# A change to a kernel

A Trainium2 kernel in Tile. Each change is traced through the code before it is run; then its result is given, and at the end why.

## The reference

~~~python
import numpy as np
import jax
import jax.numpy as jnp
def _softmax(x, axis=-1):
    return jax.nn.softmax(x, axis=axis)
def _gelu(x):
    return jax.nn.gelu(x, approximate=True)
def _silu(x):
    return jax.nn.silu(x)
def _sigmoid(x):
    return jax.nn.sigmoid(x)
def _layernorm(x, axis=-1, eps=1e-5):
    m = jnp.mean(x, axis=axis, keepdims=True)
    v = jnp.var(x, axis=axis, keepdims=True)
    return (x - m) / jnp.sqrt(v + eps)
def _scatter_add(tgt, idx, src, axis=0):
    return tgt.at[idx].add(src)
def _segment_sum(src, seg, n):
    return jax.ops.segment_sum(src, seg, n)
kernel_name = 'mk_adj_resnorm_d1_adj_64_67bb22'
def setup_inputs(seed: int = 0):
    np.random.seed(seed)
    _w = jnp.asarray
    def _rec_inputs():
        import jax
        import jax.numpy as jnp
        _gk = jax.random.key(seed)
        x = -0.000929 + 1 * jax.random.normal(jax.random.fold_in(_gk, 1), (8, 2048, 64), jnp.float32)
        _w = (1.0 + jnp.arange(2048, dtype=jnp.float32)) ** -0.5
        _w = _w / _w.mean()
        _pij = jnp.clip(0.00390625 * _w[:, None] * _w[None, :], 0.0, 1.0)
        _a = jax.random.uniform(jax.random.fold_in(_gk, 2), (2048, 2048)) < _pij
        adj = _a.astype(jnp.int32)
        return x, adj
    x, adj = _rec_inputs()
    def _L0_gnn_setup():
        import jax, jax.numpy as jnp
        import numpy as np
        NEG = -1e+16
        LN_EPS = 1e-05
        def _gat_layer(h, mask, b):
            scores = jnp.einsum('...nd,...md->...nm', h, h)
            scores = jnp.where(mask, scores, NEG)
            attn = jax.nn.softmax(scores, axis=-1)
            return jnp.einsum('...nm,...md->...nd', attn, h) + b
        key = jax.random.key(seed)
        ks = jax.random.split(key, 6)
        B, N, C, H, D = (8, 2048, 64, 4, 64)
        x = jax.random.normal(ks[0], (B, N, C), dtype=jnp.float32)
        graph = jax.random.randint(ks[1], (N, N), 0, 2, dtype=jnp.int32)
        bnd_h = float(np.sqrt(6.0 / (C + D)))
        Wh = jax.random.uniform(ks[2], (H, D, C), jnp.float32, -bnd_h, bnd_h)
        bh = jnp.zeros((H, D), jnp.float32)
        bnd_o = float(np.sqrt(6.0 / (H * D + D)))
        Wo = jax.random.uniform(ks[3], (D, H * D), jnp.float32, -bnd_o, bnd_o)
        bo = jnp.zeros((D,), jnp.float32)
        gamma = jnp.ones((D,), jnp.float32)
        beta = jnp.zeros((D,), jnp.float32)
        return {'x': x, 'graph': graph, 'Wh': Wh, 'bh': bh, 'Wo': Wo, 'bo': bo, 'gamma': gamma, 'beta': beta}
    _L0_gnn_all = _L0_gnn_setup()
    _L0_gnn_in = {k: v for k, v in _L0_gnn_all.items() if k in ('Wh', 'bh', 'Wo', 'bo', 'gamma', 'beta', )}
    del _L0_gnn_all
    return {
        "x": x,
        "adj": adj,
        "L0_gnn_Wh": _L0_gnn_in["Wh"],
        "L0_gnn_bh": _L0_gnn_in["bh"],
        "L0_gnn_Wo": _L0_gnn_in["Wo"],
        "L0_gnn_bo": _L0_gnn_in["bo"],
        "L0_gnn_gamma": _L0_gnn_in["gamma"],
        "L0_gnn_beta": _L0_gnn_in["beta"],
    }
def reference(x, adj, L0_gnn_Wh, L0_gnn_bh, L0_gnn_Wo, L0_gnn_bo, L0_gnn_gamma, L0_gnn_beta):
    import jax
    import jax.numpy as jnp
    def _L0_gnn_ref(x, graph, Wh, bh, Wo, bo, gamma, beta):
        import jax, jax.numpy as jnp
        import numpy as np
        NEG = -1e+16
        LN_EPS = 1e-05
        def _gat_layer(h, mask, b):
            scores = jnp.einsum('...nd,...md->...nm', h, h)
            scores = jnp.where(mask, scores, NEG)
            attn = jax.nn.softmax(scores, axis=-1)
            return jnp.einsum('...nm,...md->...nd', attn, h) + b
        B, N, C = x.shape
        H, D, _ = Wh.shape
        mask = graph + jnp.eye(N, dtype=graph.dtype) > 0
        h = jnp.einsum('bnc,hdc->bhnd', x, Wh)
        out_h = _gat_layer(h, mask[None, None], bh[None, :, None, :])
        cat = jnp.transpose(out_h, (0, 2, 1, 3)).reshape(B, N, H * D)
        z = jax.nn.leaky_relu(cat, negative_slope=0.2)
        h2 = jnp.einsum('bnk,dk->bnd', z, Wo)
        out2 = _gat_layer(h2, mask[None], bo)
        z2 = jax.nn.leaky_relu(out2, negative_slope=0.2)
        mu = jnp.mean(z2, axis=-1, keepdims=True)
        var = jnp.mean(jnp.square(z2 - mu), axis=-1, keepdims=True)
        out = (z2 - mu) * jax.lax.rsqrt(var + LN_EPS) * gamma + beta
        return out
    x = _layernorm(x + _L0_gnn_ref(x, adj, L0_gnn_Wh, L0_gnn_bh, L0_gnn_Wo, L0_gnn_bo, L0_gnn_gamma, L0_gnn_beta), axis=-1)
    return x
~~~

## The kernel

This version passes the check below. Parts that the changes do not touch are left out, as marked.

~~~python
from contextlib import ExitStack
import math
import concourse.bass as bass
import concourse.tile as tile
from concourse import mybir
from concourse.masks import make_identity
from concourse._compat import with_exitstack
F32 = mybir.dt.float32
I32 = mybir.dt.int32
BF16 = mybir.dt.bfloat16
U8 = mybir.dt.uint8
U16 = mybir.dt.uint16
# ... lines 13 to 28 left out
def general_kernel(ctx: ExitStack, tc: tile.TileContext, x, adj, Wh, bh, Wo, bo, gamma, beta, out):
    nc = tc.nc
    B, N, C = x.shape
    H, D, _ = Wh.shape
    P = 128
    NB = N // P
    GI = 2
    GR = GI * P
    NG = NB // GI
# ... lines 38 to 72 left out
    def transpose_x(bp, st):
        xT[bp] = big.tile([P, N], F32, tag="xT", name=f"xT{bp}", bufs=2)
        for c in range(N // 512):
            p = bank(f"px{bp}_{c}")
# ... lines 77 to 99 left out
    hNs = [big.tile([P, NB, 3, D], F32, name=f"hN{k}") for k in range(2)]
    h2N = big.tile([P, NB, 3, D], F32, name="h2N")
# ... lines 102 to 112 left out
    class Unit:
# ... lines 114 to 117 left out
        def prepare(self):
# ... lines 119 to 127 left out
            for c in range(N // 512):
                p = bank(f"ph{n}_{c}")
# ... lines 130 to 132 left out
            for c in range(NB // 4):
                p = bank(f"pn{n}_{c}")
# ... lines 135 to 141 left out
        def scores(self, g, step):
# ... lines 143 to 145 left out
            if half == 0:
                if r not in bias:
                    load_mask(r)
                for j in range(2):
                    self.E[g, i, j] = (slot(F32, f"e{n}_{g}_{i}_{j}"),
                                       small.tile([P, 2], F32, tag="mx", name=f"mx{n}_{g}_{i}_{j}"))
            ps = [psum.tile([P, HALF], F32, tag="s", name=f"s{n}_{g}_{step}_{j}") for j in range(2)]
# ... lines 153 to 167 left out
        def values(self, g, between):
            n = self.n
            O = [psum.tile([P, GR], F32, tag=f"o{j}", name=f"o{n}_{g}_{j}", bufs=1) for j in range(2)]
            def turned(m):
                p = bank(f"pt{n}_{g}_{m}")
# ... lines 173 to 176 left out
                t = work.tile([P, 512], F32, tag="et", name=f"et{n}_{g}_{m}", bufs=2)
# ... lines 178 to 183 left out
            for m in range(NB):
# ... lines 185 to 188 left out
                ahead = turned(m + 1) if m + 1 < NB else None
                for j in range(2):
                    nc.tensor.matmul(O[j], self.hN[:, m, j:j + 2, :].rearrange("p a d -> p (a d)"),
                                     t[:, j * GR:(j + 1) * GR], start=(m == 0), stop=(m == NB - 1))
# ... lines 193 to 197 left out
            rz = work.tile([P, GR], F32, tag="rz", name=f"rz{n}_{g}")
            z = work.tile([P, GR], F32, tag="z", name=f"z{n}_{g}")
# ... lines 200 to 207 left out
        def project(self, g, z):
            p = bank(f"pp{self.n}_{g}")
# ... lines 210 to 224 left out
        def finish(self, g, z):
            n, K = self.n, 2 * GI
            p = bank(f"pf{n}_{g}")
# ... lines 228 to 232 left out
            y = work.tile([P, K, D], F32, tag="y", name=f"y{n}_{g}", bufs=2)
            def norm(src, tag):
                st = small.tile([P, 4, K], F32, tag="st", name=f"st{n}_{g}_{tag}", bufs=2)
                sq = work.tile([P, K, D], F32, tag="rz", name=f"sq{n}_{g}_{tag}")
# ... lines 237 to 292 left out
def fast_kernel(ctx: ExitStack, tc: tile.TileContext, x, adj, Wh, bh, Wo, bo, gamma, beta, out, flag):
    nc = tc.nc
    B, N, C = x.shape
    H, D, _ = Wh.shape
    P = 128
    NB = N // P
# ... lines 299 to 302 left out
    ROW = Q * PW
# ... lines 304 to 314 left out
    assert NS * SET == N - BASE and HUB % 4 == 0 and BASE <= HUB <= 64 and NS % S10 == 0 and (NS - ROT) % S10 == 0
# ... lines 316 to 332 left out
    dram = ctx.enter_context(tc.tile_pool(name="scratch", bufs=1, space=bass.MemoryType.DRAM))
# ... lines 334 to 340 left out
    def two(name, tag="s", **kw):
# ... lines 342 to 344 left out
    def rows_tile(name):
# ... lines 346 to 363 left out
    table1 = dram.tile([N, ROW], F32, name="table1")
# ... lines 365 to 374 left out
    maskh = const.tile([P, NB, HUB * H], U8, name="maskh")
# ... lines 376 to 383 left out
    def start_x(i):
        t = xrow[i] = rows_tile(f"x{i}")
# ... lines 386 to 388 left out
        runs = list(spans(i * P, P))
# ... lines 390 to 395 left out
    def save_x(i):
        nc.sync.dma_start(out=table1[i * P:(i + 1) * P, :], in_=xrow[i].rearrange("n q c -> n (q c)"))
# ... lines 398 to 448 left out
    def weights():
        pw = two("pw")
# ... lines 451 to 460 left out
    def more_weights():
        po = two("po")
# ... lines 463 to 497 left out
    def hub_mask(k):
        pm = two(f"pm{k}")[:, 0, :8 * HUB]
# ... lines 500 to 510 left out
    def hub_mask_sets(b0):
        pm = two(f"pms{b0}")[:, 0, :]
# ... lines 513 to 520 left out
    def hub_columns():
        py = two("pyh")
# ... lines 523 to 528 left out
    def turn_x(i):
        tp = two(f"px{i}")
        turn(tp[:, 0, :], xrow[i])
        nc.scalar.copy(xT[:, :, i * P:(i + 1) * P], tp[:, 0, :].rearrange("c (q n) -> c q n", q=Q))
    def hub_scores(i, lower):
        sps = [two(f"sh{i}_{t}") for t in range(2)]
# ... lines 535 to 556 left out
    def hub_values(i, t):
        for v in range(2):
            for k in range(2):
                for p in range(2):
                    for u in range(2):
                        c0 = (2 * p + k) * HW + (2 * v + u) * HV
                        nc.tensor.matmul(hubo[t][half(u), v, k * PO + p * K1:k * PO + (p + 1) * K1], hub_es[i % 2][t][:, c0:c0 + 64],
                                         xrow[i][:, 2 * t + k, sums(p)], start=(i == 0 and k == 0 and p == 0),
                                         stop=(i == NB - 1), skip_group_check=True)
# ... lines 566 to 620 left out
    def load_adj(r, t, m):
# ... lines 622 to 624 left out
        raw = early.tile([120, NCH], I32, tag="raw", name=f"raw{r}_{t}_{m}", bufs=3)
        nc.sync.dma_start(out=raw[ns:np_], in_=byset[1:, s0:s0 + ns, m * NCH:(m + 1) * NCH])
        (_, node, n), = firsts(s0, ns)
        nc.sync.dma_start(out=raw[:ns], in_=adj[node:node + n, m * NCH:(m + 1) * NCH])
        if m == 0:
            ahead[r, t] = early.tile([120, 2, HALFN + 80], BF16, tag="a", name=f"a{r}_{t}", bufs=5)
# ... lines 631 to 634 left out
        if m == 1:
# ... lines 636 to 638 left out
            for h in range(2):
# ... lines 640 to 647 left out
                assert c + w <= NS
# ... lines 649 to 659 left out
    def make_keys(r, t3, new):
        n = in_round[r]
        groups = [(t, min(S10, n - S10 * t)) for t in range(3 * t3, min(3 * t3 + 3, (n + S10 - 1) // S10))]
        pk = new(f"pk{r}_{t3}")
        for b in range(2):
            for i, (t, ns) in enumerate(groups):
                for h in range(2):
                    c = (2 * t3 + h) * 32
                    nc.tensor.matmul(pk[c:c + 32, b, :], powers_of(ns, t % 3), ahead[r, t][:ns * SET, h, b * 512:(b + 1) * 512],
                                     start=(i == 0), stop=False, tile_position=(0, c))
            for h in range(2):
                c = (2 * t3 + h) * 32
                nc.tensor.matmul(pk[c:c + 32, b, :], adds, number[:, h, b * 512:(b + 1) * 512],
                                 start=False, stop=True, tile_position=(0, c))
        part = slice(2 * t3 * 32, (2 * t3 + 2) * 32)
        keep_keys(keys[r % 2][part, :], pk[part], nc.vector.tensor_copy if r == 0 else nc.scalar.copy)
    def pick(r):
# ... lines 677 to 679 left out
        def top(src, dst, last):
            def job():
# ... lines 682 to 684 left out
            return job
# ... lines 686 to 699 left out
        runs = [(64 * k, s0 + w_r * k, min(w_r, n_r - w_r * k)) for k in range((n_r + w_r - 1) // w_r)]
        def slots():
            nc.vector.tensor_copy(over[:, 2 * r + 1:2 * r + 2], best[:, P - 1:P])
            pb = two(f"pb{r}")[:, 0, :] if r == 0 else bank[0]
# ... lines 704 to 710 left out
        slots.turns = True
        todo.append(slots)
        def members(a, b):
            def job():
# ... lines 715 to 721 left out
            return job
# ... lines 723 to 733 left out
    def gather(table, s, layer, new):
        t = rows[layer, s] = new(f"g{layer}_{s}")
        if layer == 1:
            s = set0(s // 2) + s % 2
        bound = {} if layer == 2 and place(s) < RING else dict(bounds_check=N - 1, oob_is_err=False)
        nc.gpsimd.indirect_dma_start(out=t.rearrange("n q c -> n (q c)"), out_offset=None, in_=table,
                                     in_offset=bass.IndirectOffsetOnAxis(ap=index[:, s:s + 1], axis=0), **bound)
    def own_rows(m):
        s0, w = quad(m)
        t = held["x", m] = work.tile([P, 2 * GM], F32, tag="xo", name=f"xo{m}", bufs=2)
        src = xT[:, :, BASE:].rearrange("c q (k s) -> c s q k", s=NS)[:, s0:s0 + w]
        nc.gpsimd.tensor_copy(t[:, :w * Q * SET].rearrange("c (s q k) -> c s q k", s=w, q=Q), src)
# ... lines 746 to 804 left out
        for hp in range(HP):
            for p in range(2):
                src = z[:, hp, :, p * 4 * SET:(p + 1) * 4 * SET].rearrange("k s (w n) -> k s w n", w=4)
                dst = ph[half(p), :].rearrange("k (w s n) -> k s w n", w=4, s=2)
                nc.tensor.matmul(dst, woT[:, hp, :], src, start=(hp == 0), stop=(hp == HP - 1))
    def keep_own(g, ph):
        t = held["own", g] = work.tile([P, GM], F32, tag="own", name=f"own{g}")
        nc.vector.tensor_copy(t, ph)
        nc.gpsimd.tensor_copy(own[:, :, set0(g) * SET:(set0(g) + 2) * SET].rearrange("c q (j n) -> c j q n", j=2),
                              t.rearrange("c (j q n) -> c j q n", j=2, q=Q))
    def second_rows(g, pr):
        nc.tensor.transpose(pr, held.pop(("own", g)), ident)
    def keep_rows(g, pr):
        r = rowts[g % 4]
        nc.vector.tensor_tensor(r[:GM, 1:1 + P], pr, bob[:GM].rearrange("n p d -> n (p d)"), OP.add)
        dst = table2[BASE:, :].rearrange("(n s) (q c) -> s q n c", s=NS, q=Q)
        for j in range(2):
            (nc.scalar if j and g >= NG - 2 else nc.sync).dma_start(out=dst[set0(g) + j], in_=r[j * Q * SET:(j + 1) * Q * SET])
    xbs = [early.tile([P, 8, D], F32, name="xb"), share[5][:, :8 * D].rearrange("p (b d) -> p b d", b=8)]
    table3 = dram.tile([NV + 1, P, 8 * D], F32, name="table3")
    def nodes(v, ap, tile):
        four = tile.rearrange("(t n) b d -> n t b d", n=32)
        for a in range(2):
            s = 8 * v + 4 * a
            w = min(4, NS - s)
            if w <= 0:
                continue
            for t in range(4):
                p0 = t * 32 + a * SET
                rest = ap[2 * (t % 2) + t // 2::4, BASE:, :].rearrange("f (k s) c -> k f s c", s=NS)[1:, :, s:s + w, :]
                yield (tile[p0 + 1:p0 + SET].rearrange("p (f w) c -> p f (w c)", f=2)[:, :, :w * D],
                       rest.rearrange("k f s c -> k f (s c)"))
            for s1, node, n in firsts(s, w):
                for t in range(2):
                    k0 = s1 - s
                    yield (four[a * SET][2 * t:2 * t + 2].rearrange("u (f w) c -> u f (w c)", f=2)[:, :, k0 * D:(k0 + n) * D],
                           ap.rearrange("(f u v) n c -> v u f (n c)", f=2, u=2)[t, :, :, node * D:(node + n) * D])
    def load_own(v):
        t = xbs[v % len(xbs)]
        if v == NV:
            for p in range(2):
                nc.sync.dma_start(out=t[p * 64:p * 64 + HUB, :Q], in_=x[p::2, :HUB, :].rearrange("q n c -> n q c"))
            return
        for dst, src in nodes(v, x, t):
            nc.sync.dma_start(out=dst, in_=src)
    def add_beta(v):
        t = xbs[v % len(xbs)]
        nc.vector.tensor_tensor(t, t, bet.unsqueeze(1).to_broadcast([P, 8, D]), OP.add)
        nc.sync.dma_start(out=table3[v], in_=t.rearrange("p b d -> p (b d)"))
    todo = {}
    def more(n):
        for _ in range(n):
            if pieces:
                load_adj(*pieces.pop(0))
    make_powers()
    nc.gpsimd.memset(over, 0.0)
    nc.gpsimd.memset(cand, 0.0)
    make_lows()
    more(2)
    turn_x(0)
    weights()
    hub_links()
    hub_columns()
    load_x(2)
    load_x(3)
    picks = []
    def some(n):
        for _ in range(n):
            if picks:
                picks.pop(0)()
    def turns():
        return bool(picks) and getattr(picks[0], "turns", False)
    hub_es = [es, [work.tile([P, 2, 512], F32, tag="xTg", name=f"eh{k}", bufs=3).rearrange("p a b -> p (a b)") for k in range(2)]]
    for e in es + hub_es[1]:
        nc.vector.memset(e[:, 4 * HW:964], 1.0)
    saved = 0
    LOOK = 5
    hubo += [two(f"oh{t}", "o") for t in range(2)]
    for i in range(NB):
        if ROWS <= i + 4 < NB:
# ... lines 885 to 901 stand in the diff
            load_parameters()
            nc.gpsimd.memset(rall[:, NG:, :], 1.0)
            nc.gpsimd.memset(rall2, 1.0)
            for k in range(SET):
                nc.gpsimd.memset(bits[:, k:k + 1], N << k)
            nc.gpsimd.memset(shifts[:, 2:3], EPS)
            nc.gpsimd.memset(ones, 1.0)
            for t in rowts + xbs[:1]:
                nc.gpsimd.memset(t, 1.0)
        lower = [i < 2 or i > 13 or i > 4 and t == 0 for t in range(2)]
        sp = hub_scores(i, lower)
        for t in range(2):
# ... lines 914 to 920 stand in the diff
            make_numbers()
        else:
            for t in range(2):
                hub_values(i - 1, t)
        if i == 1:
            hub_mask(1)
        if i + 2 < NB:
# ... lines 928 to 936 stand in the diff
        if i in (12, 13, 14):
            hub_mask_sets((i - 12) * 8)
    tp = two("t_0")
    for j in range(2):
        turn(tp[:, j, :], rows[1, j])
    held["T", 1, 0] = work.tile([P, 2, 512], F32, tag="xTg", name="xTg0", bufs=3)
    nc.scalar.copy(held["T", 1, 0], tp)
    for g in range(2):
        cat = two(f"cat_{g}")
        columns(g, cat)
        keep_columns(g, cat)
    for t in range(2):
        hub_values(NB - 1, t)
    assert saved == NB
    rest = [job for job in picks if getattr(job, "later", False)]
    for job in picks:
        if job not in rest:
            job()
    for t in range(2):
        hub_end(t)
    for e in es:
        nc.vector.memset(e[:, 16 * M:16 * M + 64 - M], 1.0)
    begin.close()
    psumk = ctx.enter_context(tc.tile_pool(name="psumk", reuse_waits="tile", bufs=1, space=bass.MemoryType.PSUM))
    bank = [psumk.tile([P, 512], F32, name=f"bank{k}") for k in range(2)]
    begin = ExitStack()
    psum1 = begin.enter_context(tc.tile_pool(name="psum1", reuse_waits="tile", bufs=1, space=bass.MemoryType.PSUM))
    def one(name, tag):
        return psum1.tile([P, 2, 512], F32, tag=tag, name=name)
    def late_two(name):
        return one(name, "S")
    NU = (NS + 3) // 4
    sets = [[NS - 1]] + [list(range(4 * u, 4 * u + 4)) for u in range(NU - 1)]
    assert NS % 8 == 1
    def side(u):
        return (u - 1) % 2 if u else 0
    bd = [t.rearrange("p (k q n) -> p k q n", k=4, q=Q) for t in (share[2][:, :512], share[2][:, 512:], share[4])]
    es2 = [t.rearrange("p (b k n) -> p b k n", b=2 * Q, k=4) for t in share[:2]]
    esh = [share[5][:, k * 488:(k + 1) * 488] for k in range(2)]
    ownb = share[3][:, :Q * 2 * HUB].rearrange("c (q p n) -> c q p n", q=Q, p=2)
    linked = maskh[:, 1:10, :].rearrange("p m n -> p (m n)")[:, :NS * SET].rearrange("p (s k) -> p s k", k=SET)
    def spread_own(u):
        w = len(sets[u])
        for p in range(2):
            src = own[half(p), :, sets[u][0] * SET:(sets[u][0] + w) * SET]
            nc.scalar.copy(bd[u % 3][half(p), :w, :, 16 * p:16 * p + SET], src.rearrange("c q (k n) -> c k q n", k=w))
    def clear_own():
        nc.vector.memset(ownb, 0.0)
        for p in range(2):
            nc.vector.tensor_copy(ownb[half(p), :, p, :], ownh[half(p)].rearrange("c t (k n) -> c (t k) n", k=2))
    def clear_ends():
        nc.vector.memset(es2[0][:, :, :, 2 * SET:], 1.0)
        nc.vector.memset(es2[0][:, :, :1, SET:2 * SET], 1.0)
    def link():
        for k in (slice(0, RING - 1), slice(NS - 1, NS)):
            nc.vector.tensor_scalar(index[:, k], index[:, k], N - 1, None, OP.bitwise_and)
        nc.vector.tensor_scalar(linked, mask.rearrange("p s (k h) -> p s k h", h=H)[:, :, :, 0], 0.0, None, OP.is_equal)
    W2 = D + 2
    hub_order = [NHB] + list(range(NHB))
    oh2 = bank[1]
    def hub_block(k, t):
        b = hub_order[k]
        rows["h", k] = t
        n = BASE if b == NHB else hub_sets(b)[1] * SET
        s0 = b * S10
        src = table2[:BASE, :] if b == NHB else table2[BASE:, :].rearrange("(k s) c -> s k c", s=NS)[s0:s0 + n // SET]
        nc.sync.dma_start(out=t.rearrange("n q c -> n (q c)")[:n], in_=src)
    def hub_scores2(k, sp):
        b = hub_order[k]
        n = BASE if b == NHB else hub_sets(b)[1] * SET
        held["sh", k] = sp
        for q in range(Q):
            if b == NHB:
                keys = ownh[:, q // 2, q % 2 * HUB:q % 2 * HUB + n]
            else:
                keys = own[:, q, b * S10 * SET:b * S10 * SET + n]
            nc.tensor.matmul(sp[:n, q * 2 * HUB:(q + 1) * 2 * HUB], keys, ownb[:, q, :, :].rearrange("c p n -> c (p n)"),
                             start=True, stop=True)
    def hub_lift2(k):
        b = hub_order[k]
# ... lines 1017 to 1046 left out
    picks = rest
# ... lines 1048 to 1050 left out
    for i in range(-3, NG + 3):
# ... lines 1052 to 1076 left out
        if 0 <= i + LOOK < NG and i > -3:
            for j in range(2):
                gather(table1, 2 * (i + LOOK) + j, 1, rows_tile)
        if NG - LOOK <= i < NG - 1:
            for j in range(2):
                k = 2 * (i - NG + LOOK) + j
                hub_block(k, rows_tile(f"gh{k}"))
        if i + 6 < NG and i % 2 == 0 and i >= -2:
            own_rows((i + 6) // 2)
# ... lines 1086 to 1093 left out
        if i >= 0:
            if turns():
                some(1)
            more(1)
            if todo3 and i == todo3[0][0]:
                r = todo3.pop(0)[1:]
                make_keys(*r, late_two)
                if r == (1, 1):
                    picks += pick(1)
                    done = 2 * FIRST
            if not picks:
                ready = done
            if not picks and not todo3 and done < NS:
                picks = pick(2)
                done = NS
            assert i + 1 + LOOK >= NG or set0(i + 1 + LOOK) + 1 < ready
# ... lines 1110 to 1136 left out
        for _ in range((2 if i < 22 or i % 2 else 1) if i >= 0 else 0):
            if not turns():
                some(1)
# ... lines 1140 to 1150 left out
    assert not picks and not pieces and not todo3 and done == NS and not ahead_of_second
# ... lines 1152 to 1165 left out
    def gathers(u):
        for s in sets[u]:
            gather(table2, s, 2, rows2)
# ... lines 1169 to 1208 left out
    def norm(name, i, vals, dens, nb, store, beside=False):
# ... lines 1210 to 1230 left out
        def mean(k):
            def job():
                nc.vector.tensor_reduce(st[:, k, :], y, AX.X, OP.add)
            return job
        def centre(k):
            def square():
                sqs[k] = late.tile([P, 8, D], F32, tag="sq", name=f"sq{k}_{name}", bufs=4)[:, :nb]
                nc.scalar.square(flat(sqs[k]), flat(y))
            def job():
                nc.vector.scalar_tensor_tensor(y, col(st[:, k, :]), -1.0 / D, y, OP.mult, OP.add)
                acts.append(square)
            return job
        def var(k):
# ... lines 1244 to 1250 left out
            def job():
                roots[k] = late.tile([P, 8], F32, tag="var", name=f"var{k}_{name}", bufs=6)[:, :nb]
                nc.vector.tensor_reduce(roots[k], sqs.pop(k), AX.X, OP.add)
                acts.append(root)
            return job
# ... lines 1256 to 1289 left out
    def work_on(u, t):
        for job in jobs.pop((u, t), ()):
            job()
# ... lines 1293 to 1318 left out
    for u in range(-3, NU + 6):
        if 0 <= u < NU:
# ... lines 1321 to 1328 left out
            if a == 1 or u == 0:
                parts = norm_sets((u - 1) // 2 if u else NV - 1, op)
                for job in parts[0][0]:
                    job()
# ... lines 1333 to 1347 left out
        for _ in range(2 if u == -3 else 1):
# ... lines 1349 to 1368 left out
    assert not jobs and not acts
# ... lines 1370 to 1400 left out
~~~

## The check

Each version is built for the chip and then run in the instruction-level simulator with its race detector on. The run must end, and the outputs must be finite and agree with the reference within bounds. A version can fail by a data race, a semaphore race, a deadlock, NaN or inf, wrong values, a read of memory that it has not written, or a refusal by the build. The simulator fills memory that was never written with NaN and refuses most reads of bytes that still belong to an earlier tile. Tile gives a tile its slot at its first write; tiles of one tag take their slots in the order in which the code first writes them, while other ready work may be reordered; a deadlock over slots is found when the kernel is built. The race detector takes semaphore waits and drains, with what follows from them, as order. Queue order serves between TensorE's matmuls and transposes, except in the row-tile case below; on another engine it does not order a compute instruction's write after an earlier compute instruction's read, whatever the distance. It also counts as data races, when nothing orders them, two engines on one PSUM bank and 32-partition quadrant, reads included; two matmuls from different row tiles of one tiling mode into one bank and quadrant; and two Pool instructions in which different Q7 cores both read or both write the same 16 partitions, the cores being counted from each operand's start partition. A wait on an engine's compute instruction covers its earlier compute instructions. Most reads of SBUF or PSUM bytes last written under another tensor's name are refused, padding included.

## Change 1, to the kernel above

~~~diff
--- before.py
+++ after.py
@@ -885,17 +885,18 @@
             start_x(i + 4)
         if i + 4 < NB:
             load_x(i + 4)
+        if i == NB - 2:
+            assert not any(getattr(job, "turns", False) for job in picks)
+            for j in range(2):
+                gather(table1, j, 1, rows_tile)
+            own_rows(0)
+            own_rows(1)
         if i == NB - 1:
-            assert not any(getattr(job, "turns", False) for job in picks)
-            for g in range(LOOK - 2):
-                for j in range(2):
-                    gather(table1, 2 * g + j, 1, rows_tile)
-                if g == 0:
-                    own_rows(0)
-                    own_rows(1)
+            for s in range(2, 2 * (LOOK - 2)):
+                gather(table1, s, 1, rows_tile)
         more(2 if i < 5 or i == NB - 1 else 1)
-        for _ in range(0 if i < 4 else 1 if i < 9 else 2):
-            if saved < min(i + 2, NB):
+        for _ in range(0 if i < 4 else 1 if i < 8 else 2):
+            if saved < min(i + (2 if i < 12 else 3), NB):
                 save_x(saved)
                 saved += 1
         if i == 9:
@@ -914,7 +915,7 @@
             hub_lift(i, t, sp[t], lower[t])
             if t == 0 and 9 <= i < 13:
                 hub_by_sets(i - 9)
-            some(2)
+            some(2 + t)
         if i == 0:
             turn_x(1)
             hub_mask(0)
@@ -928,9 +929,9 @@
             turn_x(i + 2)
         if i == 1:
             more_weights()
-        if i in (2, 4):
-            make_keys(0, (i - 2) // 2, two)
-            if i == 4:
+        if i in (2, 5):
+            make_keys(0, (i - 2) // 3, two)
+            if i == 5:
                 picks = pick(0)
         if i == 13:
             make_keys(1, 0, two)
~~~

### Trace

1. Hunks in order.
 - Hunk 1a: the gathers for sets 0 and 1, `own_rows(0)`, `own_rows(1)` and the `turns` assert move from `i == NB - 1` (15) to `i == NB - 2` (14). The gathers for s = 2..5 stay at 15. Touched: `table1`, `index`, the rows tag, `xT`, tag `xo`.
 - Hunk 1b: two saves per trip begin at i = 8 instead of 9, and the cap becomes i+3 from i = 12. Touched: `xrow`, `table1`.
 - Hunk 2: `some(2)` becomes `some(2 + t)`, so five jobs per trip instead of four.
 - Hunk 3: `make_keys(0, 1)` and `pick(0)` move from i = 4 to i = 5. Touched: tag `a`, `keys[0]`, one PSUM `two` tile.

2. Is `table1` whole when the first gather is traced? `gather(table1, j, 1, rows_tile)` may pick any row, and it now stands above the save loop of trip 14, so all 16 saves must be traced by the end of trip 13. By hand: i = 4..7 gives saved = 4. Trip 8 gives 6 (cap 10), 9 gives 8, 10 gives 10, 11 gives 12 (cap 13). Trip 12 has cap min(15,16) = 15 and gives 14. Trip 13 has cap 16 and gives 16. Under the old counts it would have been 15 here, so the altered save counts are what carries this move. The gathers come after every write of `table1`, and Tile follows the DRAM tile's accesses. The Trainium skill's DMA page says two DMAs on the same engines are not ordered and that the completion semaphore is needed; these dependences are what makes Tile emit that wait.

3. Are the rows being saved loaded by then? Trip 12 saves x12 and x13; trip 13 saves x14 and x15. `load_x(i + 4)` loads x15 at i = 11, above the save loop. x14 was loaded at i = 10. At trip 8, x4 and x5 were loaded at i = 0 and 1. Each save reads filled bytes. `assert saved == NB` holds with 16.

4. Can the save schedule hold up a row slot? `start_x(i + 4)` is reached before the saves of its trip, so slower saves would matter. Totals after each trip, old against new: 8: 5/6, 9: 7/8, 10: 9/10, 11: 11/12, 12: 13/14, 13: 15/16. The new count is never behind, so no release moves later on this account.

5. Could the moved gathers close a cycle over the rows tag? The order of first writes remains x0..x15, g0, g1, g2..g5. `ROWS` is in an omitted line. The old code at trip 15 wrote tile number 21 (g5), which needs tile 21-ROWS released. The new code still writes g5 at that place in trip 15. At trip 14 the furthest tile is g1, number 17, needing x(17-ROWS) released, four tiles older than what g5 demands one trip later. The last readers of x(k) are `hub_values(k)` in trip k+1 and `save_x(k)`, and all saves are traced by trip 13, so at trip 14 everything through x12 has its readers already traced. That needs only ROWS of at least 5, and `start_x(i + 4)`, coming before `hub_values(i - 1)`, already leans on at least six. At trip 15 the readers traced reach x13, as before. No reader of a needed tile stands behind the gather.

6. Has the index been produced? The assert and the gather both rest on how many jobs ran. Old: `pick(0)` is set late in trip 4, after that trip's `some` calls, and trips 5..14 have room for 4 each, giving room for 40 jobs before trip 15. New: it is set late in trip 5, and trips 6..13 have room for 2+3 = 5 each, which is room for 8 × 5 = 40 before trip 14. The counts agree exactly. The gathers for sets 0 and 1 see the index after the same room for 40 jobs as in the passing version, and the assert sees the same list. The gathers for s = 2..5 at trip 15 come after room for 45 jobs, more than the old 40. `range(2, 2 * (LOOK - 2))` = 2,3,4,5 equals 2g+j for g = 1,2.

7. Does any job now run before something it reads? Cumulative room for jobs after trip i, old 4(i-4) against new 5(i-5): trip 8: 16/15, trip 9: 20/20, trip 13: 36/40, trip 15: 44/50. The memsets of `bits`, `shifts`, `ones` and the others stand in one early block, above the jobs of their trip; its condition appears as `if i == 9:` in the diff context. Jobs through trip 8 fall from 16 to 15, so no job moves ahead of those memsets. From trip 10 jobs run earlier, when they are already done. The jobs that now run earlier could include ones marked `later`. The lines setting that mark are omitted. The printed `slots` takes `two(...)` when r == 0 and touches `bank` only otherwise, so the visible job has no need of the later PSUM pool.

8. `own_rows(0)` reads `xT[:, :, BASE:]` with stride NS. Could it meet unwritten columns? The last block is turned by `turn_x(i + 2)` with i = 13, that is `turn_x(15)`, at the bottom of trip 13. At the top of trip 14 all 16 blocks have been written. The destinations take the two `xo` buffers, for m = 0 and 1, with no third before the second phase. The operands are SBUF, legal for Pool.

9. `make_keys(0, 1)` a trip later: tag `a` has five slots. `load_adj` pieces: 2 before the loop, then 2 in each of trips 0..4, make 12 pieces, six tiles if each t has two pieces. Trip 5 adds one more, the seventh tile, which reuses the second tile's slot. That one was read by `make_keys(0, 0)` at trip 2. The tiles for t = 3..5 wait one trip more. The tenth tile is first written about trip 11 and wants the fifth's slot, free after trip 5. No slot wait points forward. `in_round` is omitted, but the later pieces come at one per trip.

10. PSUM tag `s`: the `two` tile of `make_keys` moves to the end of trip 5, after both `hub_lift` calls, and is drained by `keep_keys`. An extra job at t = 1 also comes after that trip's lifts. If that job is `slots`, its tile follows score tiles whose readers are already traced. The matmul groups, tile positions and output quadrants in `make_keys` are unchanged, so no new pair of row tiles meets in a bank.

11. The moved gathers write `rows[1, 0]` and `rows[1, 1]`, first read by `turn(tp[:, j, :], rows[1, j])` after the loop. The move widens their life, and no tile of that tag comes between them and g2 except in the same order. Any job of trip 14 that wrote `index` after the gathers would be a write after read on a tracked tile.

12. Weighing: the three moves fit together exactly, 16 saves and the room for 40 jobs both complete at the end of trip 13, and `xT` as well. The riskiest new access is the trip-14 gather from `table1`, closed by `if saved < min(i + (2 if i < 12 else 3), NB)`. What is left is the unseen `later` jobs and `ROWS`, neither of which shows a fault in printed lines. The forecast is that the version will pass.

Verdict before the run: it passes the check (chance of passing: 86 in 100).

### Result

The version passed the check. It also gave the right result on a Trainium2 chip.

## Why change 1 passed

A near version produced NaN or inf:

~~~text
NonfiniteError: table1_98 has 1560 nan elements, 2.7777777777777777% of the runs that the gather moves
~~~

From that version to this one:

~~~diff
--- before.py
+++ after.py
@@ -896,5 +896,5 @@
                 gather(table1, s, 1, rows_tile)
         more(2 if i < 5 or i == NB - 1 else 1)
-        for _ in range(0 if i < 4 else 1 if i < 9 else 2):
+        for _ in range(0 if i < 4 else 1 if i < 8 else 2):
             if saved < min(i + (2 if i < 12 else 3), NB):
                 save_x(saved)
~~~

The place most easily broken is the order of `save_x` and the first gather. `gather(table1, j, 1, rows_tile)` now stands in trip 14, above that trip's save loop, so it may read any row of `table1` that trips 0 to 13 have saved and no more. Tile orders a read after writes already traced; it cannot supply a write traced later. This rule comes from the code order.

With `1 if i < 8 else 2` and the cap `i + (2 if i < 12 else 3)`, `saved` is 4 after trip 7, then 6, 8, 10, 12, 14, and 16 after trip 13. Both lines are needed: a cap of i+2 in trip 13 would stop at 15.

The near version has `i < 9`. Its totals after trips 8 to 13 are 5, 7, 9, 11, 13, 15, so block 15 (rows 1920 to 2047) is written only after the trip-14 gathers. Its message, `table1_98 has 1560 nan elements` among "the runs that the gather moves", fits the gather reading that unwritten DRAM; the message does not name the rows, so block 15 is likely. In the kernel before the change those same counts were safe, because no gather stood before trip 15, and trip 14 had by then saved block 15.

The trace in hindsight. The forecast was right. Step 2 decided it, with the save count run by hand to 16 after trip 13 and the remark that the old counts give 15, which is the near version's fault. Recounted: saves 4, 6, 8, 10, 12, 14, 16; room for jobs 40 against 40 before the first gather, 50 against 44 at the end; `xT` complete after `turn_x(15)` in trip 13; the tenth `a` tile begins with piece 19, in trip 11. Step 5 rested on the unseen `ROWS`, step 7 on the unseen setting of `later`, and step 9 on the unseen `pieces` and `in_round`; the pass settles these doubts for this version. That the last index job falls within the first 40 also rests on left-out lines.

To carry over. When a gather over a DRAM table is moved to an earlier trip, count by hand how many blocks have been saved at that point in the code, with both the rate and the cap of the save loop, since a dependence covers only writes traced before the read.
